# A change to a kernel

A Trainium2 kernel in Tile for eight cores. Each change is traced through the code before it is run; then its result is given, and at the end why.

## The inputs

From the reference program:

~~~python
kernel_name = 'mk_seq_postln_d1_jaxref_r4_9e5422'
~~~

The reference program's inputs, by name, type and shape, before any split over the cores:

~~~text
L0_attn_x: bfloat16 [4, 1024, 512]
L0_attn_Wq_sem: bfloat16 [512, 512]
L0_attn_Wk_sem: bfloat16 [512, 128]
L0_attn_Wq_geo: bfloat16 [512, 512]
L0_attn_Wk_geo: bfloat16 [512, 128]
L0_attn_Wv: bfloat16 [512, 256]
L0_attn_Wo: bfloat16 [1024, 512]
L0_attn_logit_scale: bfloat16 [16]
L0_ffn_SU_ug: bfloat16 [512]
L0_ffn_SU_dp: bfloat16 [2048]
L0_ffn_Wscale_ug: bfloat16 [4096]
L0_ffn_Wscale_dp: bfloat16 [512]
L0_ffn_W_up: bfloat16 [2048, 512]
L0_ffn_W_gate: bfloat16 [2048, 512]
L0_ffn_W_down: bfloat16 [512, 2048]
~~~

## The kernel

This version passes the check below. Parts that the changes do not touch are left out, as marked.

~~~python
import numpy as np
import ml_dtypes
import concourse.bass as bass
import concourse.tile as tile
from concourse import mybir
from contextlib import ExitStack
F32 = mybir.dt.float32
BF = mybir.dt.bfloat16
ACT = mybir.ActivationFunctionType
ALU = mybir.AluOpType
AX = mybir.AxisListType
ALL8 = ("core_a", "core_b", "hbm")
NEG = -1.0e9
def input_shard_spec():
    return {
        "L0_attn_x": (("core_a", "core_b"), None, None),
        "L0_ffn_W_up": (ALL8, None),
        "L0_ffn_W_gate": (ALL8, None),
        "L0_ffn_W_down": (ALL8, None),
        "L0_ffn_Wscale_dp": (ALL8,),
    }
def _bf(a):
    return np.ascontiguousarray(np.asarray(a, np.float32).astype(ml_dtypes.bfloat16))
C_ID, C_H, C_HN, C_DS, C_M4, C_M8, C_M2, C_VM, C_END = 0, 128, 256, 384, 400, 404, 412, 414, 478
T_C, T_K, T_QR, T_M, T_LM, T_END = 0, 432, 560, 1584, 1632, 2144
# ... lines 26 to 87 left out
def kernel(tc, ins, outs):
# ... lines 89 to 91 left out
    V, S, G, PE, SY = nc.vector, nc.scalar, nc.gpsimd, nc.tensor, nc.sync
    pid = SY.partition_id()
    half = SY.snap(pid % 2)
    x_in = ins["L0_attn_x"]
    with ExitStack() as es:
        cst = es.enter_context(tc.sbuf_pool(name="cst", bufs=1))
        wk2 = es.enter_context(tc.sbuf_pool(name="wk2", bufs=2))
        ovp = es.enter_context(tc.sbuf_pool(name="ovp", bufs=1))
        psf = es.enter_context(tc.psum_pool(name="psf", bufs=5))
        psl = es.enter_context(tc.psum_pool(name="psl", bufs=3))
        def ps():
            return psf.tile([128, 512], F32, name="f")
        def pl_():
            return psl.tile([128, 512], F32, name="l")
        def pt():
            return ps()[:].bitcast(BF)
        def ptl():
            return pl_()[:].bitcast(BF)
        K = 1024
        OFF = dict(
            oall=0, wqs=0, qg=8 * K, ra=12 * K, rb=14 * K, wqG=16 * K, wT=20 * K, wkv=24 * K, z=28 * K,
            hB=32 * K, om=36 * K, bf0=32 * K, bf1=36 * K,
            hA=40 * K, wds=40 * K, wus=44 * K, wgs=46 * K, selS=48 * K, selG=49 * K, selA=50 * K,
        )
        def sb(shape, dt, name):
            if name in OFF:
                return ovp.tile(shape, dt, name=name, offset=OFF[name])
            return cst.tile(shape, dt, name=name)
        const = sb([128, C_END], BF, "const")
        wus = sb([128, 2, 512], BF, "wus")
        wgs = sb([128, 2, 512], BF, "wgs")
        vec = sb([128, 16], BF, "vec")
        xa = sb([128, 8, 512], BF, "xa")
        xv = x_in[0]
        wkv = sb([128, 4, 512], BF, "wkv")
        tab = sb([128, T_END], BF, "tab")
        wqs = sb([128, 4, 2, 512], BF, "wqs")
        lsb = sb([128, 16], BF, "lsb")
        wds = sb([64, 16, 128], BF, "wds")
        abtab = sb([128, 6], F32, "abtab")
        wo = sb([128, 8, 512], BF, "wo")
        wsc = ins["L0_ffn_Wscale_ug"]
        def ldx(dst, start, n):
            SY.dma_start(out=dst, in_=xv[bass.ds(start, n * 128), :].rearrange("(j p) d -> p j d", p=128))
        def ldt(a, b):
            SY.dma_start(out=tab[:, a:b], in_=tabs["tab"][bass.ds(half, 1), :, a:b].rearrange("a p n -> p (a n)"))
        S.dma_start(out=const[:], in_=tabs["const"][:, :])
        for nm, a, b in (("L0_attn_Wk_geo", 0, 128), ("L0_attn_Wk_sem", 128, 256), ("L0_attn_Wv", 256, 512)):
            S.dma_start(out=wkv[:, :, a:b], in_=ins[nm][:, :].rearrange("(p c) n -> p c n", c=4))
        S.dma_start(out=wus[:], in_=ins["L0_ffn_W_up"][:, :].rearrange("(t p) n -> p t n", p=128))
        S.dma_start(out=wgs[:], in_=ins["L0_ffn_W_gate"][:, :].rearrange("(t p) n -> p t n", p=128))
        G.dma_start(out=vec[:, 6:10], in_=ins["L0_ffn_SU_ug"][:].rearrange("(t p) -> p t", p=128))
        G.dma_start(out=lsb[:], in_=ins["L0_attn_logit_scale"][:].partition_broadcast(128))
        G.dma_start(out=vec[0:64, 10:11], in_=ins["L0_ffn_Wscale_dp"][:].rearrange("(t p) -> p t", p=64))
        ldx(xa[:, 3:4, :], half * 128 + 768, 1)
        ldx(xa[:, 7:8, :], half * (-128) + 896, 1)
        ldx(xa[:, 0:3, :], half * 384, 3)
        for u in range(2):
            SY.dma_start(
                out=vec[:, 2 * u : 2 * u + 2], in_=wsc[bass.ds(pid * 256 + 2048 * u, 256)].rearrange("(t p) -> p t", p=128)
            )
        SY.dma_start(out=vec[:, 4:6], in_=ins["L0_ffn_SU_dp"][bass.ds(pid * 256, 256)].rearrange("(t p) -> p t", p=128))
        ldt(0, T_QR)
        ldx(xa[:, 4:7, :], half * (-384) + 384, 3)
        for i, nm in ((1, "L0_attn_Wq_geo"), (0, "L0_attn_Wq_sem")):
            SY.dma_start(out=wqs[:, :, i, :], in_=ins[nm][:, :].rearrange("(p c) n -> p c n", c=4))
        ldt(T_QR, T_END)
        SY.dma_start(out=wo[:], in_=ins["L0_attn_Wo"][:, :].rearrange("(c p) n -> p c n", p=128))
        SY.dma_start(out=abtab[:], in_=tabs["abtab"][bass.ds(half, 1), :, :].rearrange("a p n -> p (a n)"))
        SY.dma_start(out=wds[:].rearrange("p a n -> p (a n)"), in_=ins["L0_ffn_W_down"][:, :])
        warm = sb([128, 1], F32, "warm")
        V.memset(warm[:], 0.0)
        S.activation(out=warm[:], in_=warm[:], func=ACT.Exp)
        wz = sb([128, 512], BF, "wz")
        V.memset(wz[:], 0.0)
        p = ps()
        for _ in range(11):
            PE.matmul(p[:], wz[:, 0:128], wz[:], start=True, stop=True)
        ident, hp, hn = (const[:, a : a + 128] for a in (C_ID, C_H, C_HN))
        hm4, hm8, hm2 = const[:, C_M4 : C_M4 + 4], const[:, C_M8 : C_M8 + 8], const[:, C_M2 : C_M2 + 2]
        wug = [sb([128, 8, 1024], BF, f"wug{s}") for s in range(2)]
        wd = sb([128, 8, 1024], BF, "wd")
        ces = ExitStack()
        cc = ces.enter_context(
            tc.collective(replica_groups=[list(range(8))], shared_outs=[wug[0][:], wug[1][:], wd[:]], sems=3)
        )
        xT = sb([128, 4, 5, 128], BF, "xT")
        def xpose(slot, tl, eng):
            p = ptl() if slot > 2 else pt()
            for c in range(4):
                PE.transpose(p[:, 128 * c : 128 * c + 128], xa[:, tl, c::4], ident)
            src = p[:, 0:512].rearrange("p (c t) -> p c t", c=4)
            if eng is V:
                V.tensor_copy(xT[:, :, slot, :], src)
            else:
                S.copy(xT[:, :, slot, :], src)
        xpose(3, 3, V)
        xpose(4, 7, S)
        xpose(0, 0, V)
        xpose(1, 1, S)
        xpose(2, 2, V)
        kT = sb([128, 4, 2, 256], BF, "kT")
        G.memset(kT[:], 0.0)
        knA = sb([128, 8, 2, 64], BF, "knA")
        vn = sb([128, 2, 256], BF, "vn")
        pk, pv_ = pl_(), pl_()
        for i, slot in enumerate((3, 4)):
            for c in range(4):
                PE.matmul(pk[:, 256 * i : 256 * i + 256], xT[:, c, slot, :], wkv[:, c, 0:256], start=(c == 0), stop=(c == 3))
            for c in range(4):
                PE.matmul(pv_[:, 256 * i : 256 * i + 256], xT[:, c, slot, :], wkv[:, c, 256:512], start=(c == 0), stop=(c == 3))
        pk4 = pk[:].rearrange("p (i k g d) -> p i k g d", i=2, k=2, g=4)
        t1 = sb([128, 2, 4, 32], F32, "t1")
        t2 = sb([128, 2, 4, 32], F32, "t2")
# ... lines 206 to 227 left out
        for i in range(2):
            for g in range(4):
                PE.transpose(
                    p[:, g * 256 + i * 128 : g * 256 + i * 128 + 128],
                    knA[:, 4 * i + g].rearrange("p a b -> p (a b)"),
                    ident,
                )
        for s in range(2):
            r = slice(64 * s, 64 * s + 64)
            (V.tensor_copy if s else S.copy)(kT[r, :, s, :], p[r, :].rearrange("p (g n) -> p g n", g=4))
        wsu = sb([128, 2], F32, "wsu")
        V.tensor_tensor(out=wsu[:], in0=vec[:, 0:2], in1=vec[:, 4:6], op=ALU.mult)
        sug = sb([128, 4], F32, "sug")
        V.tensor_scalar(out=sug[:], in0=vec[:, 6:10], scalar1=float(512.0**-0.5), scalar2=None, op0=ALU.mult)
        diag = sb([128, 4, 128], BF, "diag")
        for t in range(2):
            V.tensor_scalar(out=diag[:, t], in0=ident, scalar1=wsu[:, t : t + 1], scalar2=None, op0=ALU.mult)
            V.tensor_scalar(out=diag[:, 2 + t], in0=ident, scalar1=vec[:, 2 + t : 3 + t], scalar2=None, op0=ALU.mult)
        wT = sb([128, 4, 2, 2, 128], BF, "wT")
        for c in range(4):
            p = ps()
            for s in range(2):
                for u in range(2):
                    r = 2 * s + u
                    PE.matmul(
                        p[:, 128 * r : 128 * r + 128], (wgs if u else wus)[:, s, 128 * c : 128 * c + 128], diag[:, 2 * u + s], start=True, stop=True
                    )
            dst = wT[:, c].rearrange("p s u n -> p (s u n)")
            if c % 2:
                S.copy(dst, p[:])
            else:
                V.tensor_copy(dst, p[:])
        def had_mm(s):
            r = []
            for co2 in range(2):
                p = ps()
                r.append(p)
                for k in range(2):
                    co = 2 * co2 + k
                    for ci in range(4):
                        hm = hn if bin(ci & co).count("1") % 2 else hp
                        PE.matmul(
                            p[:, 256 * k : 256 * k + 256],
                            hm,
                            wT[:, ci, s].rearrange("p u n -> p (u n)"),
                            start=(ci == 0),
                            stop=(ci == 3),
                        )
            return r
        def had_evac(s, ps_, eng):
            wugm = sb([128, 4, 256], BF, f"wugm{s}")
            for co in range(4):
                src = ps_[co // 2][:, 256 * (co % 2) : 256 * (co % 2) + 256]
                if eng[co] is S:
                    S.activation(out=wugm[:, co, :], in_=src, func=ACT.Copy, scale=sug[:, co : co + 1])
                else:
                    V.tensor_scalar(out=wugm[:, co, :], in0=src, scalar1=sug[:, co : co + 1], scalar2=None, op0=ALU.mult)
            cc.remote_dma_broadcast_einops(
                wug[s][:], wugm[:].rearrange("p c n -> p (c n)"), remote_sem=cc.sems[s], repeat="R p f -> S p R f"
            )
        had_evac(0, had_mm(0), (V, S, V, S))
        selS = sb([128, 4, 4, 32], BF, "selS")
        idg = ident.rearrange("p (g d) -> p g d", g=4)
        G.tensor_copy(selS[:], idg.unsqueeze(2).to_broadcast([128, 4, 4, 32]))
        selG = sb([128, 2, 2, 2, 4, 16], BF, "selG")
        for ch in range(2):
            for s in range(2):
                src = idg[:, 2 * ch : 2 * ch + 2, 16 * s : 16 * s + 16]
                G.tensor_copy(selG[:, ch, s], src.unsqueeze(2).to_broadcast([128, 2, 4, 16]))
        selA = sb([128, 4, 64], BF, "selA")
        G.memset(selA[:], 0.0)
        G.tensor_copy(selA[:, :, 0:32], idg)
        selB = sb([128, 2, 8, 64], BF, "selB")
        G.memset(selB[:], 0.0)
        for s in range(2):
            G.tensor_copy(selB[:, s, :, 32 + 16 * s : 48 + 16 * s], ident.rearrange("p (h d) -> p h d", h=8))
        lsc = sb([128, 16], F32, "lsc")
        S.activation(out=lsc[:], in_=lsb[:], func=ACT.Exp)
        V.tensor_scalar(out=lsc[:], in0=lsc[:], scalar1=float(1.0 / np.sqrt(32.0)), scalar2=None, op0=ALU.mult)
        def head_scale(mask, n, name):
            tmp = sb([128, 16 // n, n], F32, name + "t")
            V.tensor_tensor(
                out=tmp[:],
                in0=lsc[:].rearrange("p (a n) -> p a n", n=n),
                in1=mask.unsqueeze(1).to_broadcast([128, 16 // n, n]),
                op=ALU.mult,
            )
            r = sb([128, 16 // n], F32, name)
            V.tensor_reduce(out=r[:], in_=tmp[:], axis=AX.X, op=ALU.add)
            return r
        sc4, sc8 = head_scale(hm4, 4, "sc4"), head_scale(hm8, 8, "sc8")
        z = sb([128, 4, 432], BF, "z")
        for c in range(4):
# ... lines 321 to 325 left out
            PE.matmul(p[:, 396:432], xa[:, 7, c::4], tab[:, 396:432], start=False, stop=True)
            S.copy(z[:, c], p[:, 0:432])
        zb = z[:, :, 0:396].rearrange("p c (n k) -> p c n k", k=33)
        def zmean(c, n):
            return z[:, c, 32 : 32 + 33 * (n - 1) + 1 : 33]
        wkx = sb([128, 4, 4, 2, 16], BF, "wkx")
        wkg = wkv[:, :, 0:128].rearrange("p c (g s d) -> p c g s d", g=4, s=2)
        G.tensor_scalar(out=wkx[:, :, :, 0], in0=wkg[:, :, :, 1], scalar1=-1.0, scalar2=None, op0=ALU.mult)
        G.tensor_copy(wkx[:, :, :, 1], wkg[:, :, :, 0])
        pg = ps()
        pgv = pg[:, 0:192].rearrange("p (n f) -> p n f", f=16)
        for c in range(4):
            PE.matmul(pgv, wkv[:, c, 0:128], zb[:, c, :, 0:16], start=(c == 0), stop=False)
        for c in range(4):
            PE.matmul(pgv, wkx[:, c].rearrange("p g s d -> p (g s d)"), zb[:, c, :, 16:32], start=False, stop=(c == 3))
        pm = ps()
        for c in range(4):
            PE.matmul(pm[:, 0:12], wkv[:, c, 128:256], zmean(c, 12), start=(c == 0), stop=(c == 3))
        for g in range(4):
            for c in range(4):
                for s in range(2):
                    PE.matmul(
                        pm[64 * s : 64 * s + 64, 16 + 16 * g : 16 + 16 * g + 13],
                        wkv[:, c, 256 + 64 * g : 320 + 64 * g],
                        zmean(c, 13),
                        start=False,
                        stop=(c == 3),
                        skip_group_check=True,
                    )
        gsel = sb([128, 12, 16], F32, "gsel")
        V.tensor_tensor(out=gsel[:], in0=pgv, in1=const[:, C_DS : C_DS + 16].unsqueeze(1).to_broadcast([128, 12, 16]), op=ALU.mult)
# ... lines 357 to 364 left out
        for ch in range(2):
# ... lines 366 to 380 left out
        for jj in range(2):
# ... lines 382 to 386 left out
            )
        wqG = sb([128, 4, 2, 2, 8, 16], BF, "wqG")
        for ch in range(2):
            for s in range(2):
                V.tensor_copy(
                    wqG[:, :, ch, s],
                    wqs[:, :, 1, 256 * ch : 256 * ch + 256].rearrange("p c (h s d) -> p s c h d", h=8, s=2)[:, s],
                )
        xo = xT[:, :, 0:4, :].rearrange("p c t n -> p c (t n)")
        qg = sb([128, 2, 2, 512], BF, "qg")
        qr = sb([128, 2, 2, 512], BF, "qr")
        ra = sb([128, 2, 512], BF, "ra")
        rb = sb([128, 2, 512], BF, "rb")
        cosb, sinb = tab[:, T_QR : T_QR + 512], tab[:, T_QR + 512 : T_QR + 1024]
        for ch in range(2):
# ... lines 402 to 406 left out
            G.tensor_tensor(out=qr[:, 0, ch], in0=qg[:, 0, ch], in1=cosb, op=ALU.mult)
            V.tensor_tensor(out=qr[:, 1, ch], in0=qg[:, 0, ch], in1=sinb, op=ALU.mult)
            V.tensor_tensor(out=rb[:, ch], in0=qg[:, 1, ch], in1=cosb, op=ALU.mult)
            V.tensor_tensor(out=ra[:, ch], in0=qg[:, 1, ch], in1=sinb, op=ALU.mult)
            V.tensor_tensor(out=qr[:, 1, ch], in0=qr[:, 1, ch], in1=rb[:, ch], op=ALU.add)
            V.tensor_tensor(out=qr[:, 0, ch], in0=qr[:, 0, ch], in1=ra[:, ch], op=ALU.subtract)
        qS = sb([128, 4, 512], BF, "qS")
        for g in range(4):
            p = ps()
            for c in range(4):
                PE.matmul(p[:], wqs[:, c, 0, 128 * g : 128 * g + 128], xo[:, c], start=(c == 0), stop=(c == 3))
            S.activation(out=qS[:, g, :], in_=p[:], func=ACT.Copy, scale=sc4[:, g : g + 1])
        vwo = sb([104, 2, 512], BF, "vwo")
        qL = sb([128, 8, 128], BF, "qL")
        for b in range(2):
            p = pl_()
# ... lines 423 to 431 left out
        def mexp(t):
            return tab[:, T_M + 12 * t : T_M + 12 * t + 12].unsqueeze(1).to_broadcast([128, 16, 12])
# ... lines 434 to 437 left out
        def ln_stats(zz, sfx=""):
            st = wk2.tile([128, 6], F32, name="st" + sfx)
            V.bn_stats(st[:], zz)
            mv = wk2.tile([128, 2], F32, name="mv" + sfx)
            V.bn_aggr(mv[:], st[:])
            rs = wk2.tile([128, 1], F32, name="rs" + sfx)
            V.tensor_scalar(out=rs[:], in0=mv[:, 1:2], scalar1=1e-5, scalar2=None, op0=ALU.add)
            G.tensor_tensor(out=rs[:], in0=rs[:], in1=mhalf[:], op=ALU.pow)
            return mv, rs
        def ln_apply(dst, zz, mv, rs):
            V.tensor_scalar(out=dst, in0=zz, scalar1=mv[:, 0:1], scalar2=rs[:, 0:1], op0=ALU.subtract, op1=ALU.mult)
        def ln_apply_act(dst, zz, mv, rs):
            nb = wk2.tile([128, 1], F32, name="nb")
            V.scalar_tensor_tensor(out=nb[:], in0=mv[:, 0:1], scalar=-1.0, in1=rs[:], op0=ALU.mult, op1=ALU.mult)
            S.activation(out=dst, in_=zz, func=ACT.Identity, scale=rs[:, 0:1], bias=nb[:, 0:1])
        def x2_transpose(t, q, eng):
            for c in range(4):
                PE.transpose(q[:, 128 * c : 128 * c + 128], x2[:, t, 128 * c : 128 * c + 128], ident)
            src = q[:, 0:512].rearrange("p (c n) -> p c n", c=4)
            (eng.copy if eng is S else eng.tensor_copy)(x2T[:, :, 128 * t : 128 * t + 128], src)
# ... lines 458 to 479 left out
        nm = sb([128, 16], F32, "nm")
# ... lines 481 to 483 left out
        lp = {}
        def pair_mm(hg):
            p = lp[hg] = pl_()
            PE.matmul(p[:], qL[:, hg], kT[:, hg // 2].rearrange("p s n -> p (s n)"), start=True, stop=False)
            PE.matmul(p[:], ident, lmask, start=False, stop=True)
        def pair_max(hg):
            ml = wk2.tile([128, 2], F32, name="ml")
            V.tensor_reduce(out=ml[:], in_=lp[hg][:].rearrange("p (h n) -> p h n", h=2), axis=AX.X, op=ALU.max, negate=True)
            r = slice(2 * hg, 2 * hg + 2)
            V.tensor_tensor(out=nm[:, r], in0=nm[:, r], in1=ml[:], op=ALU.min)
        def pair_exp(hg):
            for s in range(2):
                h = 2 * hg + s
                S.activation(
                    out=pl[:, h, :], in_=lp[hg][:, 256 * s : 256 * s + 256], func=ACT.Exp, bias=nm[:, h : h + 1], accum_out=lsum[:, h : h + 1]
                )
        sdp = sb([64, 1], F32, "sdp")
        V.tensor_scalar(out=sdp[:], in0=vec[0:64, 10:11], scalar1=float(2048.0**-0.5), scalar2=None, op0=ALU.mult)
        ddp = sb([64, 64], BF, "ddp")
        V.tensor_scalar(out=ddp[:], in0=const[0:64, C_ID : C_ID + 64], scalar1=sdp[:, 0:1], scalar2=None, op0=ALU.mult)
# ... lines 504 to 506 left out
        hA = sb([128, 16, 384], BF, "hA")
        hB = sb([128, 16, 128], BF, "hB")
        order = [2 * r + s for s in range(2) for r in range(8)]
        def wsl(m, u, c):
            o = 256 * c + 128 * u
            return wug[m % 2][:, m // 2, o : o + 128]
        up = {}
        def up_mm(m):
            pgt, pu = up[m] = ps(), ps()
            for dstp, u in ((pgt, 1), (pu, 0)):
                for c in range(4):
                    PE.matmul(dstp[:, 0:384], wsl(m, u, c), x2T[:, c, 0:384], start=(c == 0), stop=(c == 3))
        def up_act(m):
            pgt, pu = up[m]
            sg = wk2.tile([128, 384], BF, name="sg")
            S.activation(out=sg[:], in_=pgt[:, 0:384], func=ACT.Silu)
            V.tensor_tensor(out=hA[:, m, :], in0=pu[:, 0:384], in1=sg[:], op=ALU.mult)
        ET = mybir.EngineType
        es.enter_context(tc.manual_schedule(engines={ET.PE, ET.DVE, ET.Activation, ET.Pool}))
        pA, pB, pL = ps(), ps(), pl_()
        pool_scores(pA[:, 0:192], 0)
        pool_scores(pA[:, 192:384], 1)
# ... lines 529 to 538 left out
        V.tensor_reduce(out=nm[:], in_=vL, axis=AX.X, op=ALU.max, negate=True)
        S.copy(smL[:], vL)
        vwo = sb([104, 2, 512], BF, "vwo")
        for a in range(2):
            p = ps()
            for j in range(4):
                PE.matmul(p[0:104, :], vbd[:, 4 * a + j].rearrange("p h n -> p (h n)"), wo[:, 4 * a + j, :], start=(j == 0), stop=(j == 3))
            S.copy(vwo[:, a, :], p[0:104, :])
        had_evac(1, had_mm(1), (S, S, S, S))
        V.tensor_reduce(out=suR[:], in_=smR[:], axis=AX.X, op=ALU.add)
        V.reciprocal(suR[:], suR[:])
        V.tensor_tensor(out=ppR[:, :, 0:12], in0=smR[:], in1=suR[:].unsqueeze(2).to_broadcast([128, 48, 12]), op=ALU.mult)
        V.tensor_scalar(
            out=ppR[:, 0:16, 0:12], in0=ppR[:, 0:16, 0:12], scalar1=abtab[:, 0:1], scalar2=abtab[:, 4:5], op0=ALU.mult, op1=ALU.add
        )
        q = pt()
        for k in range(6):
            PE.transpose(q[0:104, 128 * k : 128 * k + 128], ppR[:, 8 * k : 8 * k + 8].rearrange("p h n -> p (h n)"), ident)
        pair_max(0)
        pair_exp(0)
        V.tensor_copy(pTR[:].rearrange("p a n -> p (a n)"), q[0:104, 0:768])
        pair_mm(2)
        pair_max(1)
        pair_exp(1)
        pos = []
        for t in range(3):
            p = ps()
            pos.append(p)
            PE.matmul(p[:], ident, xa[:, t, :], start=True, stop=False)
            for a in range(2):
                PE.matmul(p[:], pTR[:, 2 * t + a, :], vwo[:, a, :], start=False, stop=(a == 1))
        ms = [ln_stats(pos[0][:], "0"), ln_stats(pos[1][:], "1")]
        ln_apply_act(x2[:, 0, :], pos[0][:], *ms[0])
        ms.append(ln_stats(pos[2][:], "2"))
        ln_apply_act(x2[:, 1, :], pos[1][:], *ms[1])
        pair_mm(3)
        x2_transpose(0, pt(), V)
        ln_apply_act(x2[:, 2, :], pos[2][:], *ms[2])
        pair_max(2)
        pair_exp(2)
        x2_transpose(1, pt(), V)
        pair_mm(4)
        pair_max(3)
        pair_exp(3)
        x2_transpose(2, pt(), V)
        pair_mm(5)
        pair_max(4)
        pair_exp(4)
        cc.wait_inc(cc.sems[0], 16, acquire=[wug[0][:]])
        up_mm(order[0])
        pair_mm(6)
        pair_max(5)
        pair_exp(5)
        pair_mm(7)
        up_mm(order[1])
        pair_max(6)
        pair_exp(6)
        pair_max(7)
        pair_exp(7)
        exL = sb([128, 16, 12], F32, "exL")
        G.tensor_tensor(out=smL[:], in0=smL[:], in1=nm[:].unsqueeze(2).to_broadcast([128, 16, 12]), op=ALU.add)
        S.activation(out=exL[:], in_=smL[:], func=ACT.Exp)
        up_act(order[0])
        su = sb([128, 16], F32, "su")
        V.tensor_reduce(out=su[:], in_=exL[:], axis=AX.X, op=ALU.add)
        V.tensor_tensor(out=su[:], in0=su[:], in1=lsum[:], op=ALU.add)
        ri = sb([128, 16], F32, "ri")
        V.reciprocal(ri[:], su[:])
        G.tensor_tensor(out=ppL[:, :, 0:12], in0=exL[:], in1=ri[:].unsqueeze(2).to_broadcast([128, 16, 12]), op=ALU.mult)
        up_act(order[1])
        aT = sb([128, 8, 128], BF, "aT")
        wdT = sb([128, 16, 64], BF, "wdT")
        bf0 = sb([128, 16, 64], F32, "bf0")
        bf1 = sb([128, 16, 64], F32, "bf1")
        wdm = sb([128, 16, 64], BF, "wdm")
        def wd_transpose():
            for a in range(2):
                p = pl_()
                for m in range(8):
                    PE.matmul(p[:, 64 * m : 64 * m + 64], wds[:, 8 * a + m, :], ddp[:], start=True, stop=True)
                S.copy(wdT[:, 8 * a : 8 * a + 8, :].rearrange("p a n -> p (a n)"), p[:])
        def wd_hadamard():
            for a in range(2):
                p = pl_()
# ... lines 623 to 634 left out
            )
        def norm(g):
            for h in range(4 * g, 4 * g + 4):
                V.tensor_scalar(out=pl[:, h, :], in0=pl[:, h, :], scalar1=ri[:, h : h + 1], scalar2=None, op0=ALU.mult)
        plTs = {}
        def ptrans(g):
            q = ptl()
            qv = q[:].rearrange("p (h i n) -> p h i n", h=4, i=2)
            for h in range(4):
                for i in range(2):
                    PE.transpose(qv[:, h, i], pl[:, 4 * g + h, 128 * i : 128 * i + 128], ident)
            plTs[g] = plT = wk2.tile([128, 4, 2, 128], BF, name="plT")
            (S.copy if g % 2 else V.tensor_copy)(plT[:].rearrange("p h i n -> p (h i n)"), q[:])
        def pvmul(g):
            pa = pl_()
            for s in range(2):
                for i in range(2):
                    PE.matmul(
                        pa[64 * s : 64 * s + 64, 0:256],
                        vn[:, i, 64 * g : 64 * g + 64],
                        plTs[g][:].rearrange("p (a s) i n -> p s i a n", s=2)[:, s, i],
                        start=(i == 0),
                        stop=(i == 1),
                    )
            (V.tensor_copy if g % 2 else S.copy)(aT[:, 2 * g : 2 * g + 2, :].rearrange("p a n -> p (a n)"), pa[:, 0:256])
        pTL = sb([104, 2, 128], BF, "pTL")
        loc = {}
        def ppl_trans():
            q = ptl()
            for a in range(2):
                PE.transpose(q[0:104, 128 * a : 128 * a + 128], ppL[:, 8 * a : 8 * a + 8].rearrange("p h n -> p (h n)"), ident)
            V.tensor_copy(pTL[:].rearrange("p a n -> p (a n)"), q[0:104, 0:256])
        def out_proj():
            p = loc["p"] = pl_()
            PE.matmul(p[:], ident, xa[:, 3, :], start=True, stop=False)
            for a in range(2):
                PE.matmul(p[:], pTL[:, a, :], vwo[:, a, :], start=False, stop=False)
            for j in range(8):
                PE.matmul(p[:], aT[:, j, :], wo[:, j, :], start=False, stop=(j == 7))
        def local_ln():
            mv, rs = ln_stats(loc["p"][:], "3")
            ln_apply(x2[:, 3, :], loc["p"][:], mv, rs)
        steps = {
            2: (wd_transpose, lambda: norm(0)),
            3: (wd_hadamard, lambda: norm(1)),
            4: (lambda: ptrans(0), lambda: norm(2)),
            5: (lambda: pvmul(0), lambda: ptrans(1), lambda: norm(3)),
            6: (lambda: pvmul(1), lambda: ptrans(2)),
            7: (lambda: pvmul(2), lambda: ptrans(3)),
            8: (lambda: pvmul(3), ppl_trans),
            10: (out_proj, local_ln),
            13: (lambda: x2_transpose(3, ptl(), V),),
        }
        for k in range(2, 16):
            if k == 8:
                cc.wait_inc(cc.sems[1], 16, acquire=[wug[1][:]])
            for f in steps.get(k, ()):
                f()
            up_mm(order[k])
            up_act(order[k])
        cc.wait_inc(cc.sems[2], 16, acquire=[wd[:]])
        ces.close()
        om = sb([128, 4, 512], BF, "om")
        oall = sb([128, 4, 8, 512], BF, "oall")
        c2 = es.enter_context(
            tc.collective(replica_groups=[list(range(8))], shared_outs=[oall[:, t] for t in range(4)], sems=4)
        )
        def up_b():
            for b in range(4):
                pgt, pu = ps(), ps()
                ms = order[4 * b : 4 * b + 4]
                for dstp, u in ((pgt, 1), (pu, 0)):
                    for k, m in enumerate(ms):
                        for c in range(4):
                            PE.matmul(dstp[:, 128 * k : 128 * k + 128], wsl(m, u, c), x2T[:, c, 384:512], start=(c == 0), stop=(c == 3))
                sg = wk2.tile([128, 512], BF, name="sgB")
                S.activation(out=sg[:], in_=pgt[:], func=ACT.Silu)
                V.tensor_tensor(
                    out=hB[:, ms[0] : ms[0] + 7 : 2, :],
                    in0=pu[:].rearrange("p (k n) -> p k n", k=4),
                    in1=sg[:].rearrange("p (k n) -> p k n", k=4),
                    op=ALU.mult,
                )
        def down(t):
            p = pl_()
            if t == 3:
                PE.matmul(p[:], ident, x2[:, t, :], start=True, stop=False)
            for k, m in enumerate(order):
                lh = hA[:, m, 128 * t : 128 * t + 128] if t < 3 else hB[:, m, :]
                PE.matmul(
                    p[:].rearrange("p (r o) -> p r o", r=8),
                    lh,
                    wd[:, :, 64 * m : 64 * m + 64],
                    start=(k == 0 and t < 3),
                    stop=(k == 15),
                )
            if t < 3:
                zz = wk2.tile([128, 512], F32, name="zz")
                V.tensor_tensor(out=zz[:], in0=p[:], in1=x2[:, t, :], op=ALU.add)
                src = zz
            else:
                src = p
            mv, rs = ln_stats(src[:], "o")
            ln_apply(om[:, t, :], src[:], mv, rs)
            c2.remote_dma_broadcast_einops(oall[:, t], om[:, t, :], remote_sem=c2.sems[t], repeat="R p f -> S p R f")
            c2.wait_inc(c2.sems[t], 16, acquire=[oall[:, t]])
            ov = out[:, :, :]
            for h in range(2):
                base = 384 * h + 128 * t if t < 3 else 768 + 128 * h
                src = oall[:, t].rearrange("p (b h) d -> p h b d", h=2)[:, h]
                SY.dma_start(out=ov[:, base : base + 128, :].rearrange("b p d -> p b d"), in_=src)
        down(0)
        down(1)
        up_b()
        down(2)
        down(3)
~~~

## The check

Each version is built for the chip and then run in the instruction-level simulator with its race detector on. The run must end, and the outputs must be finite and agree with the reference within bounds. A version can fail by a data race, a semaphore race, a deadlock, NaN or inf, wrong values, a read of memory that it has not written, or a refusal by the build. The simulator fills memory that was never written with NaN and refuses most reads of bytes that still belong to an earlier tile. Tile gives a tile its slot at its first write; tiles of one tag take their slots in the order in which the code first writes them, while other ready work may be reordered; a deadlock over slots is found when the kernel is built.

## Change 1, to the kernel above

~~~diff
--- before.py
+++ after.py
@@ -109,7 +109,7 @@
             return pl_()[:].bitcast(BF)
         K = 1024
         OFF = dict(
-            oall=0, wqs=0, qg=8 * K, ra=12 * K, rb=14 * K, wqG=16 * K, wT=20 * K, wkv=24 * K, z=28 * K,
+            oall=0, wqs=0, qg=8 * K, ra=12 * K, rb=14 * K, wqG=16 * K, wT=20 * K, wkg=24 * K, wks=25 * K, wv=26 * K, z=28 * K,
             hB=32 * K, om=36 * K, bf0=32 * K, bf1=36 * K,
             hA=40 * K, wds=40 * K, wus=44 * K, wgs=46 * K, selS=48 * K, selG=49 * K, selA=50 * K,
         )
@@ -123,9 +123,11 @@
         vec = sb([128, 16], BF, "vec")
         xa = sb([128, 8, 512], BF, "xa")
         xv = x_in[0]
-        wkv = sb([128, 4, 512], BF, "wkv")
+        wkg = sb([128, 4, 128], BF, "wkg")
+        wks = sb([128, 4, 128], BF, "wks")
+        wv = sb([128, 4, 256], BF, "wv")
         tab = sb([128, T_END], BF, "tab")
-        wqs = sb([128, 4, 2, 512], BF, "wqs")
+        wqs = sb([128, 2, 4, 512], BF, "wqs")
         lsb = sb([128, 16], BF, "lsb")
         wds = sb([64, 16, 128], BF, "wds")
         abtab = sb([128, 6], F32, "abtab")
@@ -135,35 +137,43 @@
             SY.dma_start(out=dst, in_=xv[bass.ds(start, n * 128), :].rearrange("(j p) d -> p j d", p=128))
         def ldt(a, b):
             SY.dma_start(out=tab[:, a:b], in_=tabs["tab"][bass.ds(half, 1), :, a:b].rearrange("a p n -> p (a n)"))
+        gpid = G.partition_id()
+        ldx(xa[:, 3:4, :], half * 128 + 768, 1)
         S.dma_start(out=const[:], in_=tabs["const"][:, :])
-        for nm, a, b in (("L0_attn_Wk_geo", 0, 128), ("L0_attn_Wk_sem", 128, 256), ("L0_attn_Wv", 256, 512)):
-            S.dma_start(out=wkv[:, :, a:b], in_=ins[nm][:, :].rearrange("(p c) n -> p c n", c=4))
-        S.dma_start(out=wus[:], in_=ins["L0_ffn_W_up"][:, :].rearrange("(t p) n -> p t n", p=128))
-        S.dma_start(out=wgs[:], in_=ins["L0_ffn_W_gate"][:, :].rearrange("(t p) n -> p t n", p=128))
-        G.dma_start(out=vec[:, 6:10], in_=ins["L0_ffn_SU_ug"][:].rearrange("(t p) -> p t", p=128))
-        G.dma_start(out=lsb[:], in_=ins["L0_attn_logit_scale"][:].partition_broadcast(128))
-        G.dma_start(out=vec[0:64, 10:11], in_=ins["L0_ffn_Wscale_dp"][:].rearrange("(t p) -> p t", p=64))
-        ldx(xa[:, 3:4, :], half * 128 + 768, 1)
+        for nm, dst in (("L0_attn_Wk_geo", wkg), ("L0_attn_Wk_sem", wks), ("L0_attn_Wv", wv)):
+            S.dma_start(out=dst[:], in_=ins[nm][:, :].rearrange("(p c) n -> p c n", c=4))
         ldx(xa[:, 7:8, :], half * (-128) + 896, 1)
         ldx(xa[:, 0:3, :], half * 384, 3)
-        for u in range(2):
-            SY.dma_start(
-                out=vec[:, 2 * u : 2 * u + 2], in_=wsc[bass.ds(pid * 256 + 2048 * u, 256)].rearrange("(t p) -> p t", p=128)
-            )
-        SY.dma_start(out=vec[:, 4:6], in_=ins["L0_ffn_SU_dp"][bass.ds(pid * 256, 256)].rearrange("(t p) -> p t", p=128))
         ldt(0, T_QR)
         ldx(xa[:, 4:7, :], half * (-384) + 384, 3)
-        for i, nm in ((1, "L0_attn_Wq_geo"), (0, "L0_attn_Wq_sem")):
-            SY.dma_start(out=wqs[:, :, i, :], in_=ins[nm][:, :].rearrange("(p c) n -> p c n", c=4))
-        ldt(T_QR, T_END)
+        G.dma_start(out=lsb[:], in_=ins["L0_attn_logit_scale"][:].partition_broadcast(128))
+        for u in range(2):
+            G.dma_start(
+                out=vec[:, 2 * u : 2 * u + 2], in_=wsc[bass.ds(gpid * 256 + 2048 * u, 256)].rearrange("(t p) -> p t", p=128)
+            )
+        G.dma_start(out=vec[:, 4:6], in_=ins["L0_ffn_SU_dp"][bass.ds(gpid * 256, 256)].rearrange("(t p) -> p t", p=128))
+        G.dma_start(out=vec[:, 6:10], in_=ins["L0_ffn_SU_ug"][:].rearrange("(t p) -> p t", p=128))
+        SY.dma_start(out=wqs[:, 1], in_=ins["L0_attn_Wq_geo"][:, :].rearrange("(p c) n -> p c n", c=4))
+        ldt(T_QR, T_LM)
+        SY.dma_start(out=wus[:], in_=ins["L0_ffn_W_up"][:, :].rearrange("(t p) n -> p t n", p=128))
+        SY.dma_start(out=wgs[:], in_=ins["L0_ffn_W_gate"][:, :].rearrange("(t p) n -> p t n", p=128))
+        SY.dma_start(out=wqs[:, 0], in_=ins["L0_attn_Wq_sem"][:, :].rearrange("(p c) n -> p c n", c=4))
+        ldt(T_LM, T_END)
         SY.dma_start(out=wo[:], in_=ins["L0_attn_Wo"][:, :].rearrange("(c p) n -> p c n", p=128))
+        SY.dma_start(out=wds[:].rearrange("p a n -> p (a n)"), in_=ins["L0_ffn_W_down"][:, :])
+        G.dma_start(out=vec[0:64, 10:11], in_=ins["L0_ffn_Wscale_dp"][:].rearrange("(t p) -> p t", p=64))
         SY.dma_start(out=abtab[:], in_=tabs["abtab"][bass.ds(half, 1), :, :].rearrange("a p n -> p (a n)"))
-        SY.dma_start(out=wds[:].rearrange("p a n -> p (a n)"), in_=ins["L0_ffn_W_down"][:, :])
         warm = sb([128, 1], F32, "warm")
         V.memset(warm[:], 0.0)
         S.activation(out=warm[:], in_=warm[:], func=ACT.Exp)
         wz = sb([128, 512], BF, "wz")
         V.memset(wz[:], 0.0)
+        kT = sb([128, 4, 2, 256], BF, "kT")
+        selA = sb([128, 4, 64], BF, "selA")
+        selB = sb([128, 2, 8, 64], BF, "selB")
+        V.memset(selA[:], 0.0)
+        V.memset(selB[:], 0.0)
+        V.memset(kT[:], 0.0)
         p = ps()
         for _ in range(11):
             PE.matmul(p[:], wz[:, 0:128], wz[:], start=True, stop=True)
@@ -175,6 +185,17 @@
         cc = ces.enter_context(
             tc.collective(replica_groups=[list(range(8))], shared_outs=[wug[0][:], wug[1][:], wd[:]], sems=3)
         )
+        selS = sb([128, 4, 4, 32], BF, "selS")
+        idg = ident.rearrange("p (g d) -> p g d", g=4)
+        G.tensor_copy(selS[:], idg.unsqueeze(2).to_broadcast([128, 4, 4, 32]))
+        selG = sb([128, 2, 2, 2, 4, 16], BF, "selG")
+        for ch in range(2):
+            for s in range(2):
+                src = idg[:, 2 * ch : 2 * ch + 2, 16 * s : 16 * s + 16]
+                G.tensor_copy(selG[:, ch, s], src.unsqueeze(2).to_broadcast([128, 2, 4, 16]))
+        G.tensor_copy(selA[:, :, 0:32], idg)
+        for s in range(2):
+            G.tensor_copy(selB[:, s, :, 32 + 16 * s : 48 + 16 * s], ident.rearrange("p (h d) -> p h d", h=8))
         xT = sb([128, 4, 5, 128], BF, "xT")
         def xpose(slot, tl, eng):
             p = ptl() if slot > 2 else pt()
@@ -190,16 +211,16 @@
         xpose(0, 0, V)
         xpose(1, 1, S)
         xpose(2, 2, V)
-        kT = sb([128, 4, 2, 256], BF, "kT")
-        G.memset(kT[:], 0.0)
         knA = sb([128, 8, 2, 64], BF, "knA")
         vn = sb([128, 2, 256], BF, "vn")
         pk, pv_ = pl_(), pl_()
         for i, slot in enumerate((3, 4)):
             for c in range(4):
-                PE.matmul(pk[:, 256 * i : 256 * i + 256], xT[:, c, slot, :], wkv[:, c, 0:256], start=(c == 0), stop=(c == 3))
+                PE.matmul(pk[:, 256 * i : 256 * i + 128], xT[:, c, slot, :], wkg[:, c], start=(c == 0), stop=(c == 3))
             for c in range(4):
-                PE.matmul(pv_[:, 256 * i : 256 * i + 256], xT[:, c, slot, :], wkv[:, c, 256:512], start=(c == 0), stop=(c == 3))
+                PE.matmul(pk[:, 256 * i + 128 : 256 * i + 256], xT[:, c, slot, :], wks[:, c], start=(c == 0), stop=(c == 3))
+            for c in range(4):
+                PE.matmul(pv_[:, 256 * i : 256 * i + 256], xT[:, c, slot, :], wv[:, c], start=(c == 0), stop=(c == 3))
         pk4 = pk[:].rearrange("p (i k g d) -> p i k g d", i=2, k=2, g=4)
         t1 = sb([128, 2, 4, 32], F32, "t1")
         t2 = sb([128, 2, 4, 32], F32, "t2")
@@ -235,72 +256,6 @@
         for s in range(2):
             r = slice(64 * s, 64 * s + 64)
             (V.tensor_copy if s else S.copy)(kT[r, :, s, :], p[r, :].rearrange("p (g n) -> p g n", g=4))
-        wsu = sb([128, 2], F32, "wsu")
-        V.tensor_tensor(out=wsu[:], in0=vec[:, 0:2], in1=vec[:, 4:6], op=ALU.mult)
-        sug = sb([128, 4], F32, "sug")
-        V.tensor_scalar(out=sug[:], in0=vec[:, 6:10], scalar1=float(512.0**-0.5), scalar2=None, op0=ALU.mult)
-        diag = sb([128, 4, 128], BF, "diag")
-        for t in range(2):
-            V.tensor_scalar(out=diag[:, t], in0=ident, scalar1=wsu[:, t : t + 1], scalar2=None, op0=ALU.mult)
-            V.tensor_scalar(out=diag[:, 2 + t], in0=ident, scalar1=vec[:, 2 + t : 3 + t], scalar2=None, op0=ALU.mult)
-        wT = sb([128, 4, 2, 2, 128], BF, "wT")
-        for c in range(4):
-            p = ps()
-            for s in range(2):
-                for u in range(2):
-                    r = 2 * s + u
-                    PE.matmul(
-                        p[:, 128 * r : 128 * r + 128], (wgs if u else wus)[:, s, 128 * c : 128 * c + 128], diag[:, 2 * u + s], start=True, stop=True
-                    )
-            dst = wT[:, c].rearrange("p s u n -> p (s u n)")
-            if c % 2:
-                S.copy(dst, p[:])
-            else:
-                V.tensor_copy(dst, p[:])
-        def had_mm(s):
-            r = []
-            for co2 in range(2):
-                p = ps()
-                r.append(p)
-                for k in range(2):
-                    co = 2 * co2 + k
-                    for ci in range(4):
-                        hm = hn if bin(ci & co).count("1") % 2 else hp
-                        PE.matmul(
-                            p[:, 256 * k : 256 * k + 256],
-                            hm,
-                            wT[:, ci, s].rearrange("p u n -> p (u n)"),
-                            start=(ci == 0),
-                            stop=(ci == 3),
-                        )
-            return r
-        def had_evac(s, ps_, eng):
-            wugm = sb([128, 4, 256], BF, f"wugm{s}")
-            for co in range(4):
-                src = ps_[co // 2][:, 256 * (co % 2) : 256 * (co % 2) + 256]
-                if eng[co] is S:
-                    S.activation(out=wugm[:, co, :], in_=src, func=ACT.Copy, scale=sug[:, co : co + 1])
-                else:
-                    V.tensor_scalar(out=wugm[:, co, :], in0=src, scalar1=sug[:, co : co + 1], scalar2=None, op0=ALU.mult)
-            cc.remote_dma_broadcast_einops(
-                wug[s][:], wugm[:].rearrange("p c n -> p (c n)"), remote_sem=cc.sems[s], repeat="R p f -> S p R f"
-            )
-        had_evac(0, had_mm(0), (V, S, V, S))
-        selS = sb([128, 4, 4, 32], BF, "selS")
-        idg = ident.rearrange("p (g d) -> p g d", g=4)
-        G.tensor_copy(selS[:], idg.unsqueeze(2).to_broadcast([128, 4, 4, 32]))
-        selG = sb([128, 2, 2, 2, 4, 16], BF, "selG")
-        for ch in range(2):
-            for s in range(2):
-                src = idg[:, 2 * ch : 2 * ch + 2, 16 * s : 16 * s + 16]
-                G.tensor_copy(selG[:, ch, s], src.unsqueeze(2).to_broadcast([128, 2, 4, 16]))
-        selA = sb([128, 4, 64], BF, "selA")
-        G.memset(selA[:], 0.0)
-        G.tensor_copy(selA[:, :, 0:32], idg)
-        selB = sb([128, 2, 8, 64], BF, "selB")
-        G.memset(selB[:], 0.0)
-        for s in range(2):
-            G.tensor_copy(selB[:, s, :, 32 + 16 * s : 48 + 16 * s], ident.rearrange("p (h d) -> p h d", h=8))
         lsc = sb([128, 16], F32, "lsc")
         S.activation(out=lsc[:], in_=lsb[:], func=ACT.Exp)
         V.tensor_scalar(out=lsc[:], in0=lsc[:], scalar1=float(1.0 / np.sqrt(32.0)), scalar2=None, op0=ALU.mult)
@@ -329,24 +284,24 @@
         def zmean(c, n):
             return z[:, c, 32 : 32 + 33 * (n - 1) + 1 : 33]
         wkx = sb([128, 4, 4, 2, 16], BF, "wkx")
-        wkg = wkv[:, :, 0:128].rearrange("p c (g s d) -> p c g s d", g=4, s=2)
-        G.tensor_scalar(out=wkx[:, :, :, 0], in0=wkg[:, :, :, 1], scalar1=-1.0, scalar2=None, op0=ALU.mult)
-        G.tensor_copy(wkx[:, :, :, 1], wkg[:, :, :, 0])
+        wkg5 = wkg[:].rearrange("p c (g s d) -> p c g s d", g=4, s=2)
+        G.tensor_scalar(out=wkx[:, :, :, 0], in0=wkg5[:, :, :, 1], scalar1=-1.0, scalar2=None, op0=ALU.mult)
+        G.tensor_copy(wkx[:, :, :, 1], wkg5[:, :, :, 0])
         pg = ps()
         pgv = pg[:, 0:192].rearrange("p (n f) -> p n f", f=16)
         for c in range(4):
-            PE.matmul(pgv, wkv[:, c, 0:128], zb[:, c, :, 0:16], start=(c == 0), stop=False)
+            PE.matmul(pgv, wkg[:, c], zb[:, c, :, 0:16], start=(c == 0), stop=False)
         for c in range(4):
             PE.matmul(pgv, wkx[:, c].rearrange("p g s d -> p (g s d)"), zb[:, c, :, 16:32], start=False, stop=(c == 3))
         pm = ps()
         for c in range(4):
-            PE.matmul(pm[:, 0:12], wkv[:, c, 128:256], zmean(c, 12), start=(c == 0), stop=(c == 3))
+            PE.matmul(pm[:, 0:12], wks[:, c], zmean(c, 12), start=(c == 0), stop=(c == 3))
         for g in range(4):
             for c in range(4):
                 for s in range(2):
                     PE.matmul(
                         pm[64 * s : 64 * s + 64, 16 + 16 * g : 16 + 16 * g + 13],
-                        wkv[:, c, 256 + 64 * g : 320 + 64 * g],
+                        wv[:, c, 64 * g : 64 * g + 64],
                         zmean(c, 13),
                         start=False,
                         stop=(c == 3),
@@ -390,7 +345,7 @@
             for s in range(2):
                 V.tensor_copy(
                     wqG[:, :, ch, s],
-                    wqs[:, :, 1, 256 * ch : 256 * ch + 256].rearrange("p c (h s d) -> p s c h d", h=8, s=2)[:, s],
+                    wqs[:, 1, :, 256 * ch : 256 * ch + 256].rearrange("p c (h s d) -> p s c h d", h=8, s=2)[:, s],
                 )
         xo = xT[:, :, 0:4, :].rearrange("p c t n -> p c (t n)")
         qg = sb([128, 2, 2, 512], BF, "qg")
@@ -410,11 +365,63 @@
             V.tensor_tensor(out=ra[:, ch], in0=qg[:, 1, ch], in1=sinb, op=ALU.mult)
             V.tensor_tensor(out=qr[:, 1, ch], in0=qr[:, 1, ch], in1=rb[:, ch], op=ALU.add)
             V.tensor_tensor(out=qr[:, 0, ch], in0=qr[:, 0, ch], in1=ra[:, ch], op=ALU.subtract)
+        wsu = sb([128, 2], F32, "wsu")
+        V.tensor_tensor(out=wsu[:], in0=vec[:, 0:2], in1=vec[:, 4:6], op=ALU.mult)
+        sug = sb([128, 4], F32, "sug")
+        V.tensor_scalar(out=sug[:], in0=vec[:, 6:10], scalar1=float(512.0**-0.5), scalar2=None, op0=ALU.mult)
+        diag = sb([128, 4, 128], BF, "diag")
+        for t in range(2):
+            V.tensor_scalar(out=diag[:, t], in0=ident, scalar1=wsu[:, t : t + 1], scalar2=None, op0=ALU.mult)
+            V.tensor_scalar(out=diag[:, 2 + t], in0=ident, scalar1=vec[:, 2 + t : 3 + t], scalar2=None, op0=ALU.mult)
+        wT = sb([128, 4, 2, 2, 128], BF, "wT")
+        for c in range(4):
+            p = ps()
+            for s in range(2):
+                for u in range(2):
+                    r = 2 * s + u
+                    PE.matmul(
+                        p[:, 128 * r : 128 * r + 128], (wgs if u else wus)[:, s, 128 * c : 128 * c + 128], diag[:, 2 * u + s], start=True, stop=True
+                    )
+            dst = wT[:, c].rearrange("p s u n -> p (s u n)")
+            if c % 2:
+                S.copy(dst, p[:])
+            else:
+                V.tensor_copy(dst, p[:])
+        def had_mm(s, co2):
+            p = ps()
+            for k in range(2):
+                co = 2 * co2 + k
+                for ci in range(4):
+                    hm = hn if bin(ci & co).count("1") % 2 else hp
+                    PE.matmul(
+                        p[:, 256 * k : 256 * k + 256],
+                        hm,
+                        wT[:, ci, s].rearrange("p u n -> p (u n)"),
+                        start=(ci == 0),
+                        stop=(ci == 3),
+                    )
+            return p
+        wugm = [sb([128, 4, 256], BF, f"wugm{s}") for s in range(2)]
+        def had_evac(s, co2, p, eng):
+            for k in range(2):
+                co = 2 * co2 + k
+                src = p[:, 256 * k : 256 * k + 256]
+                if eng[k] is S:
+                    S.activation(out=wugm[s][:, co, :], in_=src, func=ACT.Copy, scale=sug[:, co : co + 1])
+                else:
+                    V.tensor_scalar(out=wugm[s][:, co, :], in0=src, scalar1=sug[:, co : co + 1], scalar2=None, op0=ALU.mult)
+        def had_send(s):
+            cc.remote_dma_broadcast_einops(
+                wug[s][:], wugm[s][:].rearrange("p c n -> p (c n)"), remote_sem=cc.sems[s], repeat="R p f -> S p R f"
+            )
+        for co2 in range(2):
+            had_evac(0, co2, had_mm(0, co2), (V, S))
+        had_send(0)
         qS = sb([128, 4, 512], BF, "qS")
         for g in range(4):
             p = ps()
             for c in range(4):
-                PE.matmul(p[:], wqs[:, c, 0, 128 * g : 128 * g + 128], xo[:, c], start=(c == 0), stop=(c == 3))
+                PE.matmul(p[:], wqs[:, 0, c, 128 * g : 128 * g + 128], xo[:, c], start=(c == 0), stop=(c == 3))
             S.activation(out=qS[:, g, :], in_=p[:], func=ACT.Copy, scale=sc4[:, g : g + 1])
         vwo = sb([104, 2, 512], BF, "vwo")
         qL = sb([128, 8, 128], BF, "qL")
@@ -521,6 +528,12 @@
             sg = wk2.tile([128, 384], BF, name="sg")
             S.activation(out=sg[:], in_=pgt[:, 0:384], func=ACT.Silu)
             V.tensor_tensor(out=hA[:, m, :], in0=pu[:, 0:384], in1=sg[:], op=ALU.mult)
+        def up_tanh(m):
+            pgt, pu = up[m]
+            sg = wk2.tile([128, 384], BF, name="sg")
+            S.activation(out=sg[:], in_=pgt[:, 0:384], func=ACT.Tanh, scale=0.5)
+            V.scalar_tensor_tensor(out=sg[:], in0=sg[:], scalar=1.0, in1=pgt[:, 0:384], op0=ALU.add, op1=ALU.mult)
+            V.scalar_tensor_tensor(out=hA[:, m, :], in0=pu[:, 0:384], scalar=0.5, in1=sg[:], op0=ALU.mult, op1=ALU.mult)
         ET = mybir.EngineType
         es.enter_context(tc.manual_schedule(engines={ET.PE, ET.DVE, ET.Activation, ET.Pool}))
         pA, pB, pL = ps(), ps(), pl_()
@@ -544,7 +557,7 @@
             for j in range(4):
                 PE.matmul(p[0:104, :], vbd[:, 4 * a + j].rearrange("p h n -> p (h n)"), wo[:, 4 * a + j, :], start=(j == 0), stop=(j == 3))
             S.copy(vwo[:, a, :], p[0:104, :])
-        had_evac(1, had_mm(1), (S, S, S, S))
+        pw = [had_mm(1, 0)]
         V.tensor_reduce(out=suR[:], in_=smR[:], axis=AX.X, op=ALU.add)
         V.reciprocal(suR[:], suR[:])
         V.tensor_tensor(out=ppR[:, :, 0:12], in0=smR[:], in1=suR[:].unsqueeze(2).to_broadcast([128, 48, 12]), op=ALU.mult)
@@ -557,9 +570,8 @@
         pair_max(0)
         pair_exp(0)
         V.tensor_copy(pTR[:].rearrange("p a n -> p (a n)"), q[0:104, 0:768])
-        pair_mm(2)
+        had_evac(1, 0, pw[0], (S, S))
         pair_max(1)
-        pair_exp(1)
         pos = []
         for t in range(3):
             p = ps()
@@ -567,6 +579,9 @@
             PE.matmul(p[:], ident, xa[:, t, :], start=True, stop=False)
             for a in range(2):
                 PE.matmul(p[:], pTR[:, 2 * t + a, :], vwo[:, a, :], start=False, stop=(a == 1))
+        pair_exp(1)
+        pw.append(had_mm(1, 1))
+        pair_mm(2)
         ms = [ln_stats(pos[0][:], "0"), ln_stats(pos[1][:], "1")]
         ln_apply_act(x2[:, 0, :], pos[0][:], *ms[0])
         ms.append(ln_stats(pos[2][:], "2"))
@@ -575,6 +590,8 @@
         x2_transpose(0, pt(), V)
         ln_apply_act(x2[:, 2, :], pos[2][:], *ms[2])
         pair_max(2)
+        had_evac(1, 1, pw[1], (S, S))
+        had_send(1)
         pair_exp(2)
         x2_transpose(1, pt(), V)
         pair_mm(4)
@@ -589,23 +606,23 @@
         pair_mm(6)
         pair_max(5)
         pair_exp(5)
-        pair_mm(7)
-        up_mm(order[1])
+        up_tanh(order[0])
         pair_max(6)
         pair_exp(6)
+        up_mm(order[1])
+        pair_mm(7)
+        up_tanh(order[1])
         pair_max(7)
         pair_exp(7)
         exL = sb([128, 16, 12], F32, "exL")
         G.tensor_tensor(out=smL[:], in0=smL[:], in1=nm[:].unsqueeze(2).to_broadcast([128, 16, 12]), op=ALU.add)
         S.activation(out=exL[:], in_=smL[:], func=ACT.Exp)
-        up_act(order[0])
         su = sb([128, 16], F32, "su")
         V.tensor_reduce(out=su[:], in_=exL[:], axis=AX.X, op=ALU.add)
         V.tensor_tensor(out=su[:], in0=su[:], in1=lsum[:], op=ALU.add)
         ri = sb([128, 16], F32, "ri")
         V.reciprocal(ri[:], su[:])
         G.tensor_tensor(out=ppL[:, :, 0:12], in0=exL[:], in1=ri[:].unsqueeze(2).to_broadcast([128, 16, 12]), op=ALU.mult)
-        up_act(order[1])
         aT = sb([128, 8, 128], BF, "aT")
         wdT = sb([128, 16, 64], BF, "wdT")
         bf0 = sb([128, 16, 64], F32, "bf0")
@@ -675,14 +692,14 @@
             mv, rs = ln_stats(loc["p"][:], "3")
             ln_apply(x2[:, 3, :], loc["p"][:], mv, rs)
         steps = {
-            2: (wd_transpose, lambda: norm(0)),
-            3: (wd_hadamard, lambda: norm(1)),
-            4: (lambda: ptrans(0), lambda: norm(2)),
-            5: (lambda: pvmul(0), lambda: ptrans(1), lambda: norm(3)),
-            6: (lambda: pvmul(1), lambda: ptrans(2)),
-            7: (lambda: pvmul(2), lambda: ptrans(3)),
-            8: (lambda: pvmul(3), ppl_trans),
-            10: (out_proj, local_ln),
+            3: (wd_transpose, lambda: norm(0), lambda: norm(1)),
+            4: (wd_hadamard,),
+            5: (lambda: ptrans(0), lambda: norm(2)),
+            6: (lambda: pvmul(0), lambda: ptrans(1), lambda: norm(3)),
+            7: (lambda: pvmul(1), lambda: ptrans(2)),
+            8: (lambda: pvmul(2), lambda: ptrans(3)),
+            9: (lambda: pvmul(3), ppl_trans),
+            11: (out_proj, local_ln),
             13: (lambda: x2_transpose(3, ptl(), V),),
         }
         for k in range(2, 16):
@@ -691,7 +708,7 @@
             for f in steps.get(k, ()):
                 f()
             up_mm(order[k])
-            up_act(order[k])
+            (up_tanh if k == 2 else up_act)(order[k])
         cc.wait_inc(cc.sems[2], 16, acquire=[wd[:]])
         ces.close()
         om = sb([128, 4, 512], BF, "om")
@@ -745,6 +762,6 @@
                 SY.dma_start(out=ov[:, base : base + 128, :].rearrange("b p d -> p b d"), in_=src)
         down(0)
         down(1)
+        down(2)
         up_b()
-        down(2)
         down(3)
~~~

### Trace

**Step 1. The diff in order.**
- `OFF`: `wkv` (24K) becomes `wkg` 24K, `wks` 25K, `wv` 26K in `ovp`.
- Tiles: three K/V tiles replace `wkv`; `wqs` goes from `[128,4,2,512]` to `[128,2,4,512]`.
- Loads: reordered over SY, S and G; `vec[:, 0:6]` moves to G with `gpid`; `tab` splits at `T_LM`.
- Memsets of `kT`, `selA`, `selB` move to V; the selector copies move up.
- K/V projection: `pk` now has four column groups instead of two.
- The W_up/W_gate block (`wsu`, `diag`, `wT`, `had_*`) moves behind the rotary code and is split per `co2`.
- `wkx`, `pg`, `pm`, `wqG`, `qS`: new names and index order.
- `up_tanh` is added: V and S operations on `up[m]` and a write of `hA`.
- Manual region: `had_mm(1, ·)`, its evacuations and send, `pair_mm(2)` and `pair_exp(1)` move. `up_tanh(order[0])` now stands before `pair_max(6)`, and `up_mm(order[1])` before `pair_mm(7)`.
- `steps`: `wd_transpose` moves from k=2 to k=3, the others mostly by one; k=2 uses `up_tanh`.
- Tail: `down(2)` before `up_b()`.

**Step 2. New overlay bytes.** `wkg` is 4·128·2 = 1024 bytes, 24K to 25K; `wks` is 25K to 26K; `wv` is 4·256·2 = 2048, 26K to 28K. `z` starts at 28K and `wT` (4096 bytes) ends at 24K. `wqs` remains 8192 bytes, 0 to 8K. No new overlap arises.

**Step 3. Loads and renamed reads.** `wkg`, `wks` and `wv` are each written whole by an S DMA before the matmuls. `wqs[:, 1]` gets geo and `wqs[:, 0]` sem, and the readers use `wqs[:, 1, :, ...]` and `wqs[:, 0, c, ...]`, which match. `tab` is covered by 0..T_QR, T_QR..T_LM and T_LM..T_END. `vec` columns 0:10 are loaded on G, and column 10 on partitions 0:64 later; the only printed reader of column 10 is `sdp`, which comes after. Parts using these names may lie in left-out lines, which are not guessed at.

**Step 4. Selectors and `kT`.** Could a copy into `selA` precede its memset? `V.memset(selA[:], 0.0)` is written first and the tile is the same, so Tile orders the G copy behind it. The copies read `ident`, which the `const` DMA fills. This closes.

**Step 5. `pk` groups in one bank.** `pk[:, 0:128]` finishes c=0..3 before `pk[:, 128:256]` starts. The Trainium skill's PSUM page says that `first_mm` clears bits over the bank but leaves data. Each group is complete before the next start, so no partial sum is lost.

**Step 6. `up_tanh` operands.** First operation: `in0=sg` in SBUF, `in1=pgt` in PSUM. Second: `in0=pu` in PSUM, `in1=sg` in SBUF. Each has one PSUM tensor input. The value is 0.5·pu·pgt·(1+tanh(pgt/2)), and pgt·(1+tanh(pgt/2))/2 is SiLU, so the product is right.

**Step 7. PSUM slots `psf` around the moved Hadamard.** Five slots; first writes in order: `pw[0]`, `q`, `pos` 0..2, `pw[1]`, then three x2 transposes. `pw[1]` takes `pw[0]`'s or `q`'s slot: S evacuates `pw[0]` in `had_evac(1, 0, ...)`, and V copies `q` into `pTR`. The first x2 transpose takes the other. The second can take `pos[0]`'s, free after its `ln_apply_act`. No cycle here.

**Step 8. What does the first write of `hA` need?** `hA` is at 40K with 16·384·2 = 12288 bytes, so 40K to 52K. Below it lie `wds` (40K to 44K), `wus`, `wgs`, `selS`, `selG` and `selA`. `hA` can take its place only once those tiles are released, and a release depends on all accessors. The last printed accessor of `wds` is `wd_transpose`: `PE.matmul(..., wds[:, 8 * a + m, :], ddp[:], ...)`, for a = 0 and a = 1.

Is this truly a wait on later code? Before the change, `up_act(order[0])` already stood ahead of `wd_transpose` in the text, and m=0 covers bytes 40K to 40K+768, which are `wds` rows 0 to 2. Reading `wds` afterwards is right only if V held the `hA` write until PE had finished `wd_transpose`.

**Step 9. The old order by hand.** V passed `pair_max(6)` and `pair_max(7)` before the `hA` write. PE ran `pair_mm(7)`, `up_mm(order[1])`, then `wd_transpose`. Its two `pl_()` tiles needed two of the three `psl` slots held by pairs 5, 6 and 7. Those were freed by `pair_max` and `pair_exp` instructions that all preceded the `hA` write on V and the Silu on S. So the held write was eventually released.

**Step 10. The new order by hand.** `manual_schedule` names PE, DVE, Activation and Pool, so these follow the written order.
- V: `pair_max(5)`, `up_tanh(order[0])` first operation to `sg`, then the write of `hA[:, 0]`, then `pair_max(6)`, later `up_tanh(order[1])`, `pair_max(7)`.
- S: `pair_exp(5)`, Tanh for m=0, `pair_exp(6)`, ..., much later `S.copy(wdT...)`.
- PE: `up_mm(0)`, `pair_mm(6)`, `up_mm(2)`, `pair_mm(7)`, `up_mm(4)` at k=2, then `wd_transpose` at k=3.

Can PE reach and finish `wd_transpose` while V waits at `hA[:, 0]`? `psl` has three slots. Pairs 5, 6 and 7 hold them; pair 5 is done, since `pair_max(5)` and `pair_exp(5)` precede the stall. So `wd_transpose` a=0 may take pair 5's slot.

For a=1 a second slot is needed. Pair 6's is freed by `pair_max(6)` on V, behind the stalled write, and by `pair_exp(6)`, which needs `nm` from `pair_max(6)`. Pair 7 stands further behind. The a=0 tile itself is freed by `S.copy(wdT[:, 0:8, :]...)`, which is behind `pair_exp(6)` on S. None of the three slots can become free.

**Step 11. The cycle.** The `hA[:, 0]` write waits for the release of `wds`; that waits for the a=1 matmuls of `wd_transpose`; those wait for a `psl` slot; that waits for `pair_max(6)`; and that stands behind the `hA[:, 0]` write on V. Could `up_mm(4)` stop PE even earlier? It can use the last x2 transpose's slot and `up[0]`'s `pgt`, which was last read by the first `scalar_tensor_tensor`, so `psf` does not decide it. The `psl` cycle needs no timing and holds on every schedule.

**Step 12. Remaining places.** k=4 `wd_hadamard` is left out in part. `down(2)` before `up_b()` reads `hA` and `x2` row 2, already produced; `hB` is needed only by `down(3)`. `cc.wait_inc(cc.sems[1], ...)` stays at k=8, after `had_send(1)`. Nothing here fails earlier.

**Step 13. Forecast.** Operands, values and renamed reads close. The move of `up_tanh(order[0])` ahead of `pair_max(6)`, while its destination still waits for `wd_transpose`, closes a slot cycle. A deadlock over slots, found when the kernel is built, is expected first.

Verdict before the run: it deadlocks (chance of passing: 7 in 100).

### Result

The version deadlocked.

~~~text
concourse.bass_interp.DeadlockException: Deadlock detected!
Tile hA_574 (needed by I-798, InstTensorScalarPtr from kernel.py::536) is waiting for a slot of tag 'offset=40960 bytes=12288 bufs=1 align_bytes=32' of pool 'ovp' (bufs=1); live tiles on the bytes of that tag's free slots: wds_122.
Tile l_865 (needed by I-866, InstMatmult from kernel.py::635) is waiting for a slot of tag 'l' (without tag= or offset=, a tile's tag is its name) of pool 'psl' (bufs=3); all of that tag's slots are held by l_787, l_814, l_855.
If the tiles on a line above must be live at the same time, raise bufs= for their tag or give some of them another tag.
If tiles on the same bytes must be live at the same time, give one of them other bytes, for example with offset= or a larger ring window.
Core 0, ins I-800, InstTensorReduce from kernel.py::498 deadlocked waiting for instruction I-798, InstTensorScalarPtr from kernel.py::536 to start in instruction I-800
Core 0, ins I-801, InstTensorTensor from kernel.py::500 deadlocked waiting for instruction I-800, InstTensorReduce from kernel.py::498 to complete in instruction I-801
Core 0, ins I-802, InstActivation from kernel.py::504 deadlocked waiting for instruction I-801, InstTensorTensor from kernel.py::500 to complete in instruction I-802
Core 0, ins I-802, InstActivation from kernel.py::504 deadlocked waiting for instruction I-800, InstTensorReduce from kernel.py::498 to complete in instruction I-802
Core 0, ins I-803, InstActivation from kernel.py::504 deadlocked waiting for instruction I-801, InstTensorTensor from kernel.py::500 to complete in instruction I-803
Core 0, ins I-803, InstActivation from kernel.py::504 deadlocked waiting for instruction I-800, InstTensorReduce from kernel.py::498 to complete in instruction I-803
Core 0, ins I-803, InstActivation from kernel.py::504 deadlocked waiting for instruction I-802, InstActivation from kernel.py::504 to start in instruction I-803
[cut]
~~~

## Trying a fix

Steps 10 and 11 found this: I-798 is the write of hA_574 that waits for wds_122; I-866, in `wd_transpose`, wants l_865 while l_787, l_814 and l_855 hold `psl`; I-800 is `pair_max(6)`. Moving `wds` to 32K cuts the first wait and keeps the order.

~~~diff
--- before.py
+++ after.py
@@ -112,5 +112,5 @@
             oall=0, wqs=0, qg=8 * K, ra=12 * K, rb=14 * K, wqG=16 * K, wT=20 * K, wkg=24 * K, wks=25 * K, wv=26 * K, z=28 * K,
             hB=32 * K, om=36 * K, bf0=32 * K, bf1=36 * K,
-            hA=40 * K, wds=40 * K, wus=44 * K, wgs=46 * K, selS=48 * K, selG=49 * K, selA=50 * K,
+            hA=40 * K, wds=32 * K, wus=44 * K, wgs=46 * K, selS=48 * K, selG=49 * K, selA=50 * K,
         )
         def sb(shape, dt, name):
~~~

`wds` takes 4096 bytes, 32K to 36K, above `z` and below `bf1` and `om`, so no space is added. It now shares bytes with `bf0` and `hB`. `bf0` is likely first written in `wd_hadamard`, behind `wd_transpose`, and `hB` in `up_b`, so neither closes a cycle. The third `sg` waits only for the `hA[:, 0]` write, now free. The left-out lines and the bf16 rounding in `up_tanh` remain a moderate risk. Chance of passing: 86 in 100.

The patched version passed the check.

The run confirms that the cycle is gone and that the left-out users of `bf0` build and agree with the new place; it was not run on a chip. The patch cures the fault and keeps the moved `up_tanh`. It gives up the freedom of `bf0` and `hB` from `wds`: their first writes now wait for its last read. That `bf0` is first written in `wd_hadamard` was a guess at left-out lines.

## Why change 1 failed

By the check's text, a tile gets its slot at its first write. Of tiles placed by offset on overlapping bytes, Tile keeps the first writes in program order, and each waits for the last use of the tiles written earlier on its bytes. Such a write must not stand, in a fixed engine order, ahead of work that this last use needs. Before the change `up_act(order[0])` stood after `pair_max(7)` and `pair_exp(7)`, so `psl` slots could be released without the `hA` write.

On a chip. The build stops while the instructions are being ordered, so no program exists and nothing reaches a chip.

The trace in hindsight. The forecast before the first run was right, and by the right cause. Steps 8 and 10 decided it. Recounted, `hA[:, 0]` covers 768 bytes, which are `wds` rows 0 to 2 of 256 bytes each.

Step 10 rested on `manual_schedule` keeping the written order; the wait of the reduce for the `hA` write agrees with it. Step 11's doubt over `up_mm(4)` is settled as far as the message goes, since the PSUM tag that it names as short is `l`. Steps 3 and 12 left unseen lines open, `wd_hadamard` among them. The patched version passed with these lines in it.

To carry over. When a first write into an overlaid tile moves earlier in a fixed engine order, find the last use of each tile it replaces. Check that nothing which this use needs, its inputs and its PSUM slots included, depends on an instruction that now stands behind the write.
